# A change to a kernel

A Trainium2 kernel in raw Bass. Each change is traced through the code before it is run; then its result is given, and at the end why.

## The inputs

The reference program's inputs, by name, type and shape:

~~~text
L0_attn_x: float32 [16, 256, 256]
L0_attn_Wq: float32 [2048, 256]
L0_attn_Wk: float32 [512, 256]
L0_attn_Wv: float32 [512, 256]
L0_attn_Wo: float32 [256, 2048]
L0_attn_qn_w: float32 [128]
L0_attn_kn_w: float32 [128]
L0_ffn_gate_w: float32 [256, 768]
L0_ffn_up_w: float32 [256, 768]
L0_ffn_down_w: float32 [768, 256]
L0_ffn_gate_scale: float32 [768]
L0_ffn_up_scale: float32 [768]
L0_ffn_down_scale: float32 [256]
~~~

## The kernel

This version passes the check below. Parts that the changes do not touch are left out, as marked.

~~~python
from contextlib import ExitStack
import numpy as np
import concourse.bass as bass
from concourse import mybir
ALU = mybir.AluOpType
ACT = mybir.ActivationFunctionType
F32 = mybir.dt.float32
F32R = mybir.dt.float32r
BF16 = mybir.dt.bfloat16
I32 = mybir.dt.int32
P = 128
BATCH, T, D = 16, 256, 256
HEADS, KV, DH = 16, 4, 128
GROUP = HEADS // KV
WINDOW = 64
I = 768
KC = D // P
M = I // P
SUB = BATCH * T // P
QKV = (HEADS + 2 * KV) * DH
LN_EPS = 1e-5
RMS_EPS = 1e-6
MASKED = -1e30
# ... lines 24 to 26 left out
class Phase:
    def __init__(self, nc, stack, semaphores, prefix):
        self.nc, self.stack, self.semaphores, self.prefix = nc, stack, semaphores, prefix
    def sb(self, name, shape, dt):
        return self.stack.enter_context(self.nc.sbuf_tensor(self.prefix + name, shape, dt))
    def ps(self, name, shape=(P, 512), dt=F32):
        return self.stack.enter_context(self.nc.psum_tensor(self.prefix + name, list(shape), dt))
    def sem(self, name):
        return self.semaphores.enter_context(self.nc.semaphore(self.prefix + name))
def stand(eng):
    eng.nop(nofuse=True)
def product(pe, out, parts, start=True, stop=True):
    for n, (w, x) in enumerate(parts):
        last = pe.matmul(out, w, x, start=start and n == 0, stop=stop and n == len(parts) - 1,
                         skip_group_check=True)
    return last
def three(w_hi, w_lo, x_hi, x_lo):
    return [(w_hi, x_hi), (w_hi, x_lo), (w_lo, x_hi)]
def ffn_phase(nc, semaphores, keep, prefix, dram=None, out_dram=None):
    TILE = 512
    SUBS = TILE // P
    TILES = BATCH * T // TILE
    GU_AHEAD = 3
    SPLIT = 4
    CH = 512
    RAW = 4
    LOW_AT = {1: [3, 3, 4, 4, 5, 5], TILES - 2: [1, 3, 3, 4, 4, 5, 5], TILES - 1: [1, 2, 2, 3, 3, 4, 4]}
    assert sum(len(steps) for steps in LOW_AT.values()) == (KC * QKV + HEADS * D) // CH
    with ExitStack() as stack:
        ph = Phase(nc, stack, semaphores, prefix)
        w8 = ph.sb("w8", [P, M, 3 * D], F32R)
        stats = ph.sb("stats", [P, SUBS, 6], F32)
        mv = ph.sb("mv", [P, SUBS, 2], F32)
        var = ph.sb("var", [P, SUBS], F32)
        rstd = ph.sb("rstd", [P, SUBS], F32)
        nmr = ph.sb("nmr", [P, SUBS], F32)
        power = ph.sb("power", [P, SUBS], F32)
        y = ph.sb("y", [P, SUBS, D], F32)
        yt_hi = ph.sb("yt_hi", [P, 2, KC, TILE], F32R)
        yt_lo = ph.sb("yt_lo", [P, 2, KC, TILE], F32R)
# ... lines 67 to 72 left out
        if dram:
            raw = ph.sb("raw", [P, RAW, CH], F32)
            raw_loaded = [ph.sem(f"raw_loaded{k}") for k in range(RAW)]
            raw8, magic, q8, over, raw_scale, down_s, wrow, rope_raw = keep.early
            x_loaded = [ph.sem(f"x_loaded{t}") for t in range(TILES)]
            ffn_loaded = [ph.sem(f"ffn_loaded{m}") for m in range(M)]
            scales_loaded = ph.sem("scales_loaded")
            ident_loaded = ph.sem("ident_loaded")
            rope_loaded = ph.sem("rope_loaded")
            mask_loaded = ph.sem("mask_loaded")
            exponent = ph.sem("exponent")
            magic_ready = ph.sem("magic_ready")
            added = ph.sem("added")
            rounded = ph.sem("rounded")
            scaled_over = ph.sem("scaled_over")
            over_ready = ph.sem("over_ready")
            w8_kept = ph.sem("w8_kept")
            scales_ready = ph.sem("scales_ready")
            one_plus = ph.sem("one_plus")
            rope_ready = ph.sem("rope_ready")
            raw_hi = ph.sem("raw_hi")
            raw_split = ph.sem("raw_split")
        def chunks():
            wqkv = dram["wqkv_t"].rearrange("(k p) n -> p k n", p=P)
            wo = dram["wo_t"].rearrange("(h p) n -> p h n", p=P)
            found = []
            for k in range(KC):
                for c in range(QKV // CH):
                    at = slice(c * CH, (c + 1) * CH)
                    found.append((wqkv[:, k, at], keep.wqkv_hi[:, k, at], keep.wqkv_lo[:, k, at]))
            for c in range(HEADS * D // CH):
                at = slice(c * CH, (c + 1) * CH)
                heads = slice(c * CH // D, (c + 1) * CH // D)
                found.append((wo[:, heads, :], keep.wo_hi[:, at], keep.wo_lo[:, at]))
            return found
        gate = [ph.ps(f"gate{k}") for k in range(2)]
        up = [ph.ps(f"up{k}") for k in range(2)]
# ... lines 110 to 133 left out
        stored = ph.sem("stored")
        def wait(eng, sem, value):
            if not isinstance(value, int) or value > 0:
                eng.wait_ge(sem, value)
        def h_place(t, parity, m):
            return (parity * M + m) % SPLIT
        def chunks_of_step(t, m):
            if not dram or not isinstance(t, int):
                return []
            before = sum(len(steps) for tile, steps in LOW_AT.items() if tile < t)
            return [before + n for n, at in enumerate(LOW_AT.get(t, [])) if at == m]
        def pairs(eng, tile):
            tile(0, 0, 0, 2)
            tile(1, 1, 1, 2)
            with eng.Fori(1, TILES // 2 - 1) as pair:
                tile(2 * pair, 0, 2, 2)
                tile(2 * pair + 1, 1, 2, 2)
            tile(TILES - 2, 0, 2, 1)
            tile(TILES - 1, 1, 2, 0)
        def x_of(t):
            return keep.x[:, bass.ds(t * SUBS, SUBS), :]
        with nc.Block() as block:
            @block.tensor
            def _(pe):
                def turn_y(t):
                    pe.wait_ge(y_ready, SUBS * (t + 1))
                    wait(pe, yt_ready, KC * t)
                    for k in range(KC):
                        for s in range(SUBS):
                            last = pe.transpose(turn[k][:, s * P:(s + 1) * P], y[:, s, k * P:(k + 1) * P], keep.ident[:, :])
                        last.then_inc(turned, 1)
                def gate_up(t, parity, m):
                    step = t * M + m
                    if isinstance(t, int) and t == 0:
                        pe.wait_ge(w8_ready, m + 1 if dram else 2)
                    if m == 0:
                        pe.wait_ge(yt_ready, KC * (t + 1))
                    wait(pe, gate_used, step - 1)
                    for a, (bank, ready) in enumerate(((gate[m % 2], gate_ready), (up[m % 2], up_ready))):
                        if a:
                            wait(pe, h_ready, step - 1)
                        parts = []
                        for k in range(KC):
                            w = w8[:, m, a * D + k * P:a * D + (k + 1) * P]
                            parts += [(w, yt_hi[:, parity, k, :]), (w, yt_lo[:, parity, k, :])]
                        product(pe, bank[:, :], parts).then_inc(ready, 1)
                def down(t, parity, m):
                    step = t * M + m
                    pe.wait_ge(h_split, step + 1)
                    place = h_place(t, parity, m)
                    if m == 0:
                        wait(pe, acc_used, 2 * t)
                    w = w8[:, m, 2 * D:]
                    for s in range(SUBS):
                        at = slice(s * P, (s + 1) * P)
                        out = acc[s // 2][:, (s % 2) * D:(s % 2 + 1) * D]
                        last = product(pe, out, [(h_hi[:, place, at], w), (h_lo[:, place, at], w)],
                                       start=(m == 0 and s % 2 == 0), stop=(m == M - 1))
                    last.then_inc(down_done, 1)
                def tile(t, parity, before, after):
                    for m in range(M):
                        if m + GU_AHEAD < M:
                            gate_up(t, parity, m + GU_AHEAD)
                        elif after:
                            gate_up(t + 1, 1 - parity, m + GU_AHEAD - M)
                        down(t, parity, m)
                        if m == 0 and after:
                            turn_y(t + 1)
                if dram:
                    pe.wait_ge(ident_loaded, 16)
                turn_y(0)
                for m in range(GU_AHEAD):
                    gate_up(0, 0, m)
                pairs(pe, tile)
            @block.scalar
            def _(act):
                def normalise(t, subs):
                    act.wait_ge(nmr_ready, t + 1)
                    wait(act, turned, KC * t)
                    for s in subs:
                        act.activation(y[:, s, :], keep.x[:, bass.ds(t * SUBS + s, 1), :].rearrange("p a d -> p (a d)"), ACT.Identity,
                                       bias=nmr[:, s:s + 1], scale=rstd[:, s:s + 1]).then_inc(y_ready, 1)
                def yt_high(t, parity):
                    for k in range(KC):
                        act.wait_ge(turned, KC * t + k + 1)
                        if k == 0:
                            wait(act, up_ready, M * (t - 1))
                        act.activation(yt_hi[:, parity, k, :], turn[k][:, :], ACT.Copy).then_inc(yt_hi_ready, 1)
                def tanh(t, m):
                    step = t * M + m
                    act.wait_ge(gate_ready, step + 1)
                    wait(act, gate_used, step - 1)
                    act.activation(th[:, m % 2, :], gate[m % 2][:, :], ACT.Tanh, scale=keep.gate_half[:, m:m + 1]).then_inc(th_ready, 1)
                def tile(t, parity, before, after):
                    for m in range(M):
                        step = t * M + m
                        if m + 1 < M:
                            tanh(t, m + 1)
                        elif after:
                            tanh(t + 1, 0)
                        act.wait_ge(h_ready, step + 1)
                        wait(act, down_done, step - SPLIT + 1)
                        act.activation(h_hi[:, h_place(t, parity, m), :], h[:, m % 2, :], ACT.Copy).then_inc(h_hi_ready, 1)
                        first = dram and isinstance(t, int) and t == 0
                        if first and m >= M // 2:
                            for k in (2 * m - M, 2 * m - M + 1):
                                act.wait_ge(w8_ready, k + 1)
                                act.activation(keep.w8[:, k, :], w8[:, k, :].bitcast(F32), ACT.Copy).then_inc(w8_kept, 1)
                        for n in chunks_of_step(t, m + 1):
                            if n == 0:
                                act.wait_ge(w8_ready, M)
                                act.wait_ge(scales_ready, 3)
                                act.wait_ge(rope_ready, 8)
                            act.wait_ge(raw_loaded[n % RAW], 16 * (n // RAW + 1))
                            act.activation(chunks()[n][1], raw[:, n % RAW, :], ACT.Copy).then_inc(raw_hi, 1)
                        if m == 2 and after:
                            yt_high(t + 1, 1 - parity)
                        if first and m + GU_AHEAD < M:
                            overflow(m + GU_AHEAD)
                        if m in (4, 5) and after == 2:
                            normalise(t + 2, range(2 * (m - 4), 2 * (m - 3)))
                def overflow(m):
                    act.wait_ge(rounded, m + 1)
                    wait(act, w8_ready, m - 1)
                    act.activation(over[:, m % 2, :], q8[:, m % 2, :], ACT.Copy, scale=F8_OVER).then_inc(scaled_over, 1)
                    act.wait_ge(scaled_over, m + 1)
                    act.activation(over[:, m % 2, :], over[:, m % 2, :], ACT.Copy, scale=0.0).then_inc(over_ready, 1)
                if dram:
                    x_in = dram["x"].rearrange("b (t p) d -> p (b t) d", p=P)
                    def load_x(t):
                        act.dma_start(x_of(t), x_in[:, t * SUBS:(t + 1) * SUBS, :]).then_inc(x_loaded[t], 16)
                    load_x(0)
                    act.dma_start(keep.ident[:, :], dram["ident"]).then_inc(ident_loaded, 16)
                    act.dma_start(raw_scale[:, 0, :], dram["gate_s"]).then_inc(scales_loaded, 16)
                    act.dma_start(raw_scale[:, 1, :], dram["up_s"]).then_inc(scales_loaded, 16)
                    load_x(1)
                    act.dma_start(down_s[:, :], dram["down_s"].partition_broadcast(P)).then_inc(scales_loaded, 16)
                    act.dma_start(wrow[:, 0, :], dram["qn"].partition_broadcast(P)).then_inc(rope_loaded, 16)
                    act.dma_start(wrow[:, 1, :], dram["kn"].partition_broadcast(P)).then_inc(rope_loaded, 16)
                    act.dma_start(rope_raw[:, 0], dram["cos"].rearrange("(t p) d -> p t d", p=P)).then_inc(rope_loaded, 16)
                    act.dma_start(rope_raw[:, 1], dram["sin"].rearrange("(t p) d -> p t d", p=P)).then_inc(rope_loaded, 16)
                    act.dma_start(keep.mask[:, :], dram["mask"]).then_inc(mask_loaded, 16)
                    for t in range(2, TILES):
                        load_x(t)
                    normalise(0, range(SUBS))
                    overflow(0)
                    yt_high(0, 0)
                    overflow(1)
                    overflow(2)
                else:
                    act.activation(w8[:, 0:M // 2, :], keep.w8[:, 0:M // 2, :], ACT.Copy).then_inc(w8_ready, 1)
                    normalise(0, range(SUBS))
                    yt_high(0, 0)
                if dram:
                    act.wait_ge(scales_ready, 3)
                tanh(0, 0)
                normalise(1, range(SUBS))
                pairs(act, tile)
            @block.vector
            def _(dve):
                def statistics(t):
                    wait(dve, nmr_ready, t)
                    if dram and isinstance(t, int) and t < 4:
                        for part in range(t, t + 1 if t < 3 else TILES):
                            dve.wait_ge(x_loaded[part], 16)
                    for s in range(SUBS):
                        dve.bn_stats(stats[:, s, :], keep.x[:, bass.ds(t * SUBS + s, 1), :].rearrange("p a d -> p (a d)")).then_inc(stats_done, 1)
                    for s in range(SUBS):
                        dve.wait_ge(stats_done, SUBS * t + s + 1)
                        stand(dve)
                        dve.bn_aggr(mv[:, s, :], stats[:, s, :]).then_inc(mv_ready, 1)
                def yt_low(t, parity):
                    for k in range(KC):
                        dve.wait_ge(yt_hi_ready, KC * t + k + 1)
                        dve.tensor_tensor(yt_lo[:, parity, k, :], turn[k][:, :], yt_hi[:, parity, k, :].bitcast(F32), ALU.subtract).then_inc(yt_ready, 1)
                def scale_sums(t):
                    dve.wait_ge(down_done, M * (t + 1))
                    wait(dve, x_done, 2 * t)
                    for k in range(2):
                        scale = keep.down_half[:, None, :].broadcast_to([P, 2, D])
                        dve.tensor_tensor(scaled[:, k, :].rearrange("p (s d) -> p s d", d=D), acc[k][:, :].rearrange("p (s d) -> p s d", d=D),
                                          scale, ALU.mult).then_inc(acc_used, 1)
                def tile(t, parity, before, after):
                    for m in range(M):
                        step = t * M + m
                        dve.wait_ge(th_ready, step + 1)
                        dve.scalar_tensor_tensor(gated[:, m % 2, :], th[:, m % 2, :], 1.0, gate[m % 2][:, :], ALU.add, ALU.mult).then_inc(gate_used, 1)
                        dve.wait_ge(up_ready, step + 1)
                        dve.wait_ge(gate_used, step + 1)
                        wait(dve, h_split, step - 1)
                        dve.scalar_tensor_tensor(h[:, m % 2, :], up[m % 2][:, :], keep.gate_up[:, m:m + 1], gated[:, m % 2, :], ALU.mult, ALU.mult).then_inc(h_ready, 1)
                        if m == 1 and before:
                            scale_sums(t - 1)
                        if m == 2 and after:
                            yt_low(t + 1, 1 - parity)
                        if m == 0 and after == 2:
                            statistics(t + 2)
                        first = dram and isinstance(t, int) and t == 0
                        if first and m + GU_AHEAD < M:
                            round_weights(m + GU_AHEAD)
                        if dram and isinstance(t, int) and t == 1 and m == 0:
                            rope_tables()
                        for n in chunks_of_step(t, m):
                            hi, lo = chunks()[n][1:]
                            dve.wait_ge(raw_hi, n + 1)
                            dve.tensor_tensor(lo, raw[:, n % RAW, :], hi.bitcast(F32), ALU.subtract).then_inc(raw_split, 1)
                def round_weights(m):
                    w, mg, q = raw8[:, m, :], magic[:, m % 2, :], q8[:, m % 2, :]
                    dve.wait_ge(ffn_loaded[m], 16 * 3)
                    wait(dve, rounded, m - 1)
                    dve.tensor_scalar(mg.bitcast(I32), w.bitcast(I32), 0x7F800000, None, ALU.bitwise_and).then_inc(exponent, 1)
                    dve.wait_ge(exponent, m + 1)
                    dve.tensor_scalar(mg, mg, F8_MIN_NORMAL, F8_MAGIC, ALU.max, ALU.mult).then_inc(magic_ready, 1)
                    dve.wait_ge(magic_ready, m + 1)
                    dve.tensor_tensor(w, w, mg, ALU.add).then_inc(added, 1)
                    dve.wait_ge(added, m + 1)
                    wait(dve, w8_ready, m - 1)
                    dve.tensor_tensor(q, w, mg, ALU.subtract).then_inc(rounded, 1)
                def scale_tables():
                    dve.wait_ge(scales_loaded, 16 * 3)
                    dve.tensor_scalar(keep.gate_half[:, :], raw_scale[:, 0, :], 0.5, None, ALU.mult).then_inc(scales_ready, 1)
                    dve.scalar_tensor_tensor(keep.gate_up[:, :], raw_scale[:, 0, :], 0.5, raw_scale[:, 1, :], ALU.mult, ALU.mult).then_inc(scales_ready, 1)
                    dve.tensor_scalar(keep.down_half[:, :], down_s[:, :], 0.5, None, ALU.mult).then_inc(scales_ready, 1)
                def rope_tables():
                    dve.wait_ge(rope_loaded, 16 * 4)
                    dve.tensor_scalar(wrow[:, :, :], wrow[:, :, :], 1.0, None, ALU.add).then_inc(one_plus, 1)
                    dve.wait_ge(one_plus, 1)
                    for n in range(2):
                        w = wrow[:, n, :]
                        swapped = w.rearrange("p (s d) -> p s d", s=2)[:, ::-1, :]
                        for t in range(2):
                            dve.tensor_tensor(keep.rope[:, n, 0, t, :], rope_raw[:, 0, t, :], w, ALU.mult).then_inc(rope_ready, 1)
                            dve.tensor_tensor(keep.rope[:, n, 1, t, :].rearrange("p (s d) -> p s d", s=2),
                                              rope_raw[:, 1, t, :].rearrange("p (s d) -> p s d", s=2), swapped, ALU.mult).then_inc(rope_ready, 1)
                if dram:
                    statistics(0)
                    round_weights(0)
                    scale_tables()
                    round_weights(1)
                    yt_low(0, 0)
                    round_weights(2)
                    statistics(1)
                    dve.wait_ge(scales_ready, 3)
                else:
                    dve.tensor_copy(w8[:, M // 2:, :], keep.w8[:, M // 2:, :]).then_inc(w8_ready, 1)
                    statistics(0)
                    statistics(1)
                    yt_low(0, 0)
                pairs(dve, tile)
                scale_sums(TILES - 1)
            @block.gpsimd
            def _(pool):
                def rstd_of(t):
                    pool.wait_ge(mv_ready, SUBS * (t + 1))
                    wait(pool, y_ready, SUBS * t)
                    stand(pool)
                    pool.tensor_scalar(var[:, :], mv[:, :, 1], 1.0, LN_EPS, ALU.mult, ALU.add).then_inc(var_ready, 1)
                    pool.wait_ge(var_ready, t + 1)
                    pool.tensor_tensor(rstd[:, :], var[:, :], power[:, :], ALU.pow).then_inc(rstd_ready, 1)
                    pool.wait_ge(rstd_ready, t + 1)
                    pool.tensor_tensor(nmr[:, :], mv[:, :, 0], rstd[:, :], ALU.mult).then_inc(mr_ready, 1)
                    pool.wait_ge(mr_ready, t + 1)
                    stand(pool)
                    pool.tensor_scalar(nmr[:, :], nmr[:, :], -1.0, 1.0, ALU.mult, ALU.mult).then_inc(nmr_ready, 1)
                def finish_weights(m):
                    pool.wait_ge(over_ready, m + 1)
                    pool.tensor_tensor(w8[:, m, :], q8[:, m % 2, :], over[:, m % 2, :], ALU.add).then_inc(w8_ready, 1)
                def add_to_x(t, k):
                    pool.wait_ge(acc_used, 2 * t + k + 1)
                    at = keep.x[:, bass.ds(t * SUBS + 2 * k, 2), :].rearrange("p s d -> p (s d)")
                    pool.tensor_tensor(at, at, scaled[:, k, :], ALU.add).then_inc(x_done, 1)
                def tile(t, parity, before, after):
                    for m in range(M):
                        step = t * M + m
                        pool.wait_ge(h_hi_ready, step + 1)
                        place = h_place(t, parity, m)
                        pool.tensor_tensor(h_lo[:, place, :], h[:, m % 2, :], h_hi[:, place, :].bitcast(F32), ALU.subtract).then_inc(h_split, 1)
                        if dram and isinstance(t, int) and t == 0 and m + GU_AHEAD < M:
                            finish_weights(m + GU_AHEAD)
                        if m in (1, 2) and before:
                            add_to_x(t - 1, m - 1)
                        if m == 3 and after == 2:
                            rstd_of(t + 2)
                pool.memset(power[:, :], -0.5).then_inc(power_set, 1)
                pool.wait_ge(power_set, 1)
                rstd_of(0)
                if dram:
                    for m in range(GU_AHEAD):
                        finish_weights(m)
                rstd_of(1)
                pairs(pool, tile)
                add_to_x(TILES - 1, 0)
                add_to_x(TILES - 1, 1)
            @block.sync
            def _(sp):
                if dram:
                    gate_w = dram["gate_w"].rearrange("(k p) (m i) -> m p k i", p=P, i=P)
                    up_w = dram["up_w"].rearrange("(k p) (m i) -> m p k i", p=P, i=P)
                    down_w = dram["down_w"].rearrange("(m p) d -> m p d", p=P)
                    for m in range(M):
                        three_w = raw8[:, m, :].rearrange("p (a k i) -> p a k i", a=3, k=KC)
                        sp.dma_start(three_w[:, 0], gate_w[m]).then_inc(ffn_loaded[m], 16)
                        sp.dma_start(three_w[:, 1], up_w[m]).then_inc(ffn_loaded[m], 16)
                        sp.dma_start(raw8[:, m, 2 * D:], down_w[m]).then_inc(ffn_loaded[m], 16)
                    for n, (src, _hi, _lo) in enumerate(chunks()):
                        if n >= RAW:
                            sp.wait_ge(raw_split, n - RAW + 1)
                        place = raw[:, n % RAW, :]
                        if n >= KC * QKV // CH:
                            place = place.rearrange("p (h n) -> p h n", n=D)
                        sp.dma_start(place, src).then_inc(raw_loaded[n % RAW], 16)
                    sp.wait_ge(mask_loaded, 16)
                if out_dram is not None:
                    view = out_dram.rearrange("b (t p) d -> p (b t) d", p=P)
                    with sp.Fori(0, TILES) as t:
                        sp.wait_ge(x_done, 2 * t + 2)
                        sp.dma_start(view[:, bass.ds(t * SUBS, SUBS), :], x_of(t)).then_inc(stored, 16)
                    sp.wait_ge(stored, 16 * TILES)
RING = 7
def stages(b, g):
    if not isinstance(b, int):
        return True, True, True, True
    n, end = KV * b + g, KV * BATCH
    return n < end, n + 1 < end, 1 <= n <= end, n >= 2
def fills_of_batch(b):
    fills = []
    for g in range(KV if b < BATCH else 2):
        here, ahead, turns, sums = stages(b, g)
        two = [0, 1]
# ... lines 463 to 466 left out
        fills += [(what, g, part) for what, parts, used in order if used for part in parts]
    return fills
BEFORE = [("Y", KV - 2, 0), ("K", KV - 2, 0), ("K", KV - 2, 1)] + [(what, KV - 1, t) for what in "JTQ" for t in range(2)]
FIRST, STEADY, LAST, AFTER = (fills_of_batch(b) for b in (0, 1, BATCH - 1, BATCH))
assert len(STEADY) % RING == 0 and FIRST[-RING:] == STEADY[-RING:]
class Fills:
    def __init__(self, b):
        self.b = b
        at = b if isinstance(b, int) else 1
        steady = len(BEFORE) + len(FIRST)
        self.own = {-1: BEFORE, 0: FIRST, BATCH - 1: LAST, BATCH: AFTER}.get(at, STEADY)
        self.former = {-1: [], 0: BEFORE, BATCH: LAST}.get(at, STEADY)
        self.start = {-1: 0, 0: len(BEFORE), BATCH: steady + len(LAST)}.get(at, steady)
    def bank(self, what, g, part):
        return (self.start + self.own.index((what, g, part))) % RING
    def contents_before(self, what, g, part):
        n = self.own.index((what, g, part)) - RING
        if n >= 0:
            return self.own[n], self.b
        return (self.former[n], self.b - 1) if self.former else None
def attention_phase(nc, semaphores, keep):
    QB = T // P
    SPAN = [P, P + WINDOW]
    SPANS = sum(SPAN)
    BLOCKS = 3
    HW = GROUP * P
    K_AT, V_AT = HEADS * DH, (HEADS + KV) * DH
    with ExitStack() as stack:
        ph = Phase(nc, stack, semaphores, "a_")
# ... lines 496 to 581 left out
        out_used = ph.sem("out_used")
        def wait(eng, sem, value):
            if not isinstance(value, int) or value > 0:
                eng.wait_ge(sem, value)
        def batches(eng, slot):
            def batch(b):
                for g in range(KV):
                    slot(b, g)
            batch(0)
            with eng.Fori(1, BATCH - 1) as b:
                batch(b)
            batch(BATCH - 1)
            slot(BATCH, 0)
            slot(BATCH, 1)
        def x_sub(b, t):
            return keep.x[:, bass.ds(b * QB + t, 1), :].rearrange("p a d -> p (a d)")
        def by_head(ap):
            return ap.rearrange("p (h d) -> p h d", h=GROUP)
        def halves(ap):
            return ap.rearrange("p (h s d) -> p h s d", h=GROUP, s=2)
        with nc.Block() as block:
            @block.tensor
            def _(pe):
# ... lines 605 to 615 left out
                def begin(f, what, g, part):
                    before = f.contents_before(what, g, part)
                    if before:
                        (what0, g0, part0), b0 = before
                        pe.wait_ge(*readers[what0](b0, g0, part0))
                    return ring[f.bank(what, g, part)]
                def turn_y(f):
                    b = f.b + 1
                    bank = begin(f, "Y", KV - 2, 0)
                    pe.wait_ge(y_ready, QB * (b + 1))
                    for k in range(KC):
                        for t in range(QB):
                            last = pe.transpose(bank[:, k * T + t * P:k * T + (t + 1) * P], y[:, t, k * P:(k + 1) * P], keep.ident[:, :])
                    last.then_inc(y_turned, 1)
                def project(f, what, g, b, at, done, subs=range(QB)):
                    for t in subs:
                        bank = begin(f, what, g, t)
                        pe.wait_ge(yt_ready, b + 1)
                        parts = []
                        for k in range(KC):
                            tok = slice(t * P, (t + 1) * P)
                            parts += three(yt_hi[:, k, tok], yt_lo[:, k, tok], keep.wqkv_hi[:, k, at:at + HW], keep.wqkv_lo[:, k, at:at + HW])
                        product(pe, bank[:, :], parts).then_inc(done, 1)
                def turn_heads(bank, src, done):
                    for h in range(GROUP):
                        at = slice(h * P, (h + 1) * P)
                        last = pe.transpose(bank[:, at], src[:, at], keep.ident[:, :])
                    last.then_inc(done, 1)
                def turn_q(f, g, subs=range(QB)):
                    for t in subs:
                        bank = begin(f, "Q", g, t)
                        pe.wait_ge(q_added, QB * (KV * f.b + g + 1) + t + 1)
                        turn_heads(bank, q_cos[:, t, :], q_turned)
                def turn_k(f):
                    for t in range(QB):
                        bank = begin(f, "T", KV - 1, t)
                        pe.wait_ge(k_normed, QB * (f.b + 1) + t + 1)
                        turn_heads(bank, k_cos[:, t, :], k_turned)
# ... lines 654 to 666 left out
                def turn_probs(f, g, h):
                    bank = begin(f, "P", g, h)
                    pe.wait_ge(prob_ready, QB * (GROUP * (KV * f.b + g - 1) + h + 1))
                    for k in range(BLOCKS):
                        last = pe.transpose(bank[:, k * P:(k + 1) * P], prob[:, h, k * P:(k + 1) * P], keep.ident[:, :])
                    last.then_inc(p_turned, 1)
                def context(f, g):
                    n = KV * f.b + g - 2
                    v_at = slice((g - 2) % KV * DH, ((g - 2) % KV + 1) * DH)
                    pe.wait_ge(pt_ready, GROUP * (n + 1))
                    pe.wait_ge(v_ready, QB * (f.b + 1) if g >= 2 else QB * f.b)
                    for t in range(QB):
                        bank = begin(f, "C", g, t)
# ... lines 680 to 743 left out
            def _(act):
                def normalise(b):
                    act.wait_ge(nmr_ready, b + 1)
                    wait(act, y_turned, b)
                    for t in range(QB):
                        act.activation(y[:, t, :], x_sub(b, t), ACT.Identity, bias=nmr[:, t:t + 1], scale=rstd[:, t:t + 1]).then_inc(y_ready, 1)
                def squares_of(bank, t, ss, done):
                    for h in range(GROUP):
                        at = slice(h * P, (h + 1) * P)
                        act.activation(squares[:, t, at], bank[:, at], ACT.Square, accum_out=ss[:, t, h:h + 1]).then_inc(done, 1)
                def square_k(f):
                    b = f.b + 1
                    wait(act, k_rs_ready, b)
                    wait(act, q_squared, GROUP * QB * KV * b)
                    for t in range(QB):
                        act.wait_ge(k_sin_done, QB * b + t + 1)
                        squares_of(ring[f.bank("K", KV - 2, t)], t, k_ss, k_squared)
                def square_q(f, g, subs=range(QB)):
                    n = KV * f.b + g + 1
                    if 0 in subs:
                        wait(act, q_rs_ready, n)
                        wait(act, q_squared, GROUP * QB * n)
                        if g == KV - 1:
                            act.wait_ge(k_squared, GROUP * QB * (f.b + 2))
                    for t in subs:
                        act.wait_ge(q_sin_done, QB * n + t + 1)
                        squares_of(ring[f.bank("J", g, t)], t, q_ss, q_squared)
# ... lines 771 to 782 left out
                def high_y(f):
                    b = f.b + 1
                    act.wait_ge(y_turned, b + 1)
                    wait(act, q_projected, QB * KV * b)
                    act.activation(yt_hi[:, :, :], ring[f.bank("Y", KV - 2, 0)][:, :].rearrange("p (k t) -> p k t", k=KC), ACT.Copy).then_inc(yt_hi_ready, 1)
                def high_k(f):
                    b = f.b + 1
                    wait(act, scored, GROUP * KV * b)
                    for t in range(QB):
                        act.wait_ge(k_turned, QB * b + t + 1)
                        act.activation(kt_hi[:, :, t * P:(t + 1) * P], by_head(ring[f.bank("T", KV - 1, t)][:, :]), ACT.Copy).then_inc(kt_hi_ready, 1)
                def high_v(f):
                    wait(act, ctx_summed, QB * KV * f.b)
                    for t in range(QB):
                        act.wait_ge(v_projected, QB * f.b + t + 1)
                        act.activation(v_hi[:, t, :], ring[f.bank("V", 1, t)][:, :], ACT.Copy).then_inc(v_hi_ready, 1)
                def high_q(f, g, subs=range(QB)):
                    n = KV * f.b + g + 1
                    wait(act, scored, GROUP * n)
                    for t in subs:
                        act.wait_ge(q_turned, QB * n + t + 1)
                        act.activation(qt_hi[:, t, :], ring[f.bank("Q", g, t)][:, :], ACT.Copy).then_inc(qt_hi_ready, 1)
                def high_p(f, g, h):
                    n = KV * f.b + g - 1
                    act.wait_ge(p_turned, GROUP * n + h + 1)
                    wait(act, ctx_summed, QB * n)
                    act.activation(pt_hi[:, :, h * P:(h + 1) * P],
                                   ring[f.bank("P", g, h)][:, 0:BLOCKS * P].rearrange("p (k q) -> p k q", k=BLOCKS), ACT.Copy).then_inc(pt_hi_ready, 1)
                def high_c(f, g):
                    n = KV * f.b + g - 2
                    for t in range(QB):
                        act.wait_ge(ctx_summed, QB * n + t + 1)
                        wait(act, projected, QB * (n - 1) + t + 1)
                        act.activation(ctx_hi[:, t, :], ring[f.bank("C", g, t)][:, :], ACT.Copy).then_inc(ctx_hi_ready, 1)
# ... lines 817 to 856 left out
            def _(dve):
                def statistics(b):
                    wait(dve, nmr_ready, b)
                    for t in range(QB):
                        dve.bn_stats(stats[:, t, :], x_sub(b, t)).then_inc(stats_done, 1)
                    for t in range(QB):
                        dve.wait_ge(stats_done, QB * b + t + 1)
                        stand(dve)
                        dve.bn_aggr(mv[:, t, :], stats[:, t, :]).then_inc(mv_ready, 1)
                def rope(bank, table, t, by_cos, by_sin, cos_done, sin_done):
                    cos = keep.rope[:, table, 0, t, :]
                    sin = keep.rope[:, table, 1, t, :].rearrange("p (s d) -> p s d", s=2)
                    dve.tensor_tensor(by_head(by_cos[:, t, :]), by_head(bank[:, :]), cos[:, None, :].broadcast_to([P, GROUP, P]), ALU.mult).then_inc(cos_done, 1)
                    dve.tensor_tensor(halves(by_sin[:, t, :]), halves(bank[:, :])[:, :, ::-1, :],
                                      sin[:, None, :, :].broadcast_to([P, GROUP, 2, P // 2]), ALU.mult).then_inc(sin_done, 1)
                def rope_k(f):
                    b = f.b + 1
                    for t in range(QB):
                        dve.wait_ge(k_projected, QB * b + t + 1)
                        wait(dve, k_turned, QB * (b - 1) + t + 1)
                        rope(ring[f.bank("K", KV - 2, t)], 1, t, k_cos, k_sin, k_cos_done, k_sin_done)
                def rope_q(f, g, t):
                    n = KV * f.b + g + 1
                    dve.wait_ge(q_projected, QB * n + t + 1)
                    wait(dve, q_turned, QB * (n - 1) + t + 1)
                    rope(ring[f.bank("J", g, t)], 0, t, q_cos, q_sin, q_cos_done, q_sin_done)
# ... lines 883 to 898 left out
                def invert_totals(n, heads):
                    for h in heads:
                        dve.wait_ge(exp_done, QB * (GROUP * n + h + 1))
                        wait(dve, prob_ready, QB * (GROUP * (n - 1) + h + 1))
                        dve.reciprocal(inverse[:, h, :], total[:, h, :]).then_inc(inverse_ready, 1)
                def low(dst, hi, src, done):
                    dve.tensor_tensor(dst, src, hi.bitcast(F32), ALU.subtract).then_inc(done, 1)
                def low_y(f):
                    dve.wait_ge(yt_hi_ready, f.b + 2)
                    low(yt_lo[:, :, :], yt_hi[:, :, :], ring[f.bank("Y", KV - 2, 0)][:, :].rearrange("p (k t) -> p k t", k=KC), yt_ready)
                def low_k(f):
                    for t in range(QB):
                        at = slice(t * P, (t + 1) * P)
                        dve.wait_ge(kt_hi_ready, QB * (f.b + 1) + t + 1)
                        low(kt_lo[:, :, at], kt_hi[:, :, at], by_head(ring[f.bank("T", KV - 1, t)][:, :]), kt_ready)
                def low_v(f):
                    for t in range(QB):
                        dve.wait_ge(v_hi_ready, QB * f.b + t + 1)
                        low(v_lo[:, t, :], v_hi[:, t, :], ring[f.bank("V", 1, t)][:, :], v_ready)
                def low_q(f, g, subs=range(QB)):
                    n = KV * f.b + g + 1
                    for t in subs:
                        dve.wait_ge(qt_hi_ready, QB * n + t + 1)
                        low(qt_lo[:, t, :], qt_hi[:, t, :], ring[f.bank("Q", g, t)][:, :], qt_ready)
                def low_p(f, g, h):
                    at = slice(h * P, (h + 1) * P)
                    dve.wait_ge(pt_hi_ready, GROUP * (KV * f.b + g - 1) + h + 1)
                    low(pt_lo[:, :, at], pt_hi[:, :, at], ring[f.bank("P", g, h)][:, 0:BLOCKS * P].rearrange("p (k q) -> p k q", k=BLOCKS), pt_ready)
                def low_c(f, g):
                    n = KV * f.b + g - 2
                    for t in range(QB):
                        dve.wait_ge(ctx_hi_ready, QB * n + t + 1)
                        low(ctx_lo[:, t, :], ctx_hi[:, t, :], ring[f.bank("C", g, t)][:, :], ctx_ready)
                def add_output(b):
                    dve.wait_ge(projected, QB * KV * (b + 1))
                    at = keep.x[:, bass.ds(b * QB, QB), :].rearrange("p t d -> p (t d)")
                    dve.tensor_tensor(at, out[:, :], at, ALU.add).then_inc(out_used, 1)
# ... lines 936 to 985 left out
                def rstd_of(b):
                    pool.wait_ge(mv_ready, QB * (b + 1))
                    wait(pool, y_ready, QB * b)
                    stand(pool)
                    pool.tensor_scalar(var[:, :], mv[:, :, 1], 1.0, LN_EPS, ALU.mult, ALU.add).then_inc(var_ready, 1)
                    pool.wait_ge(var_ready, b + 1)
                    pool.tensor_tensor(rstd[:, :], var[:, :], power[:, 0, 0:QB], ALU.pow).then_inc(rstd_ready, 1)
                    pool.wait_ge(rstd_ready, b + 1)
                    pool.tensor_tensor(nmr[:, :], mv[:, :, 0], rstd[:, :], ALU.mult).then_inc(mr_ready, 1)
                    pool.wait_ge(mr_ready, b + 1)
                    stand(pool)
                    pool.tensor_scalar(nmr[:, :], nmr[:, :], -1.0, 1.0, ALU.mult, ALU.mult).then_inc(nmr_ready, 1)
                def add_k(b, t):
                    pool.wait_ge(k_sin_done, QB * b + t + 1)
                    pool.tensor_tensor(k_cos[:, t, :], k_cos[:, t, :], k_sin[:, t, :], ALU.add).then_inc(k_added, 1)
                def rs_of_k(b):
                    pool.wait_ge(k_squared, GROUP * QB * (b + 1))
                    stand(pool)
                    pool.tensor_scalar(k_ms[:, :, :], k_ss[:, :, :], 1.0 / DH, RMS_EPS, ALU.mult, ALU.add).then_inc(k_ms_ready, 1)
                    pool.wait_ge(k_ms_ready, b + 1)
                    pool.tensor_tensor(k_rs[:, :, :], k_ms[:, :, :], power[:, :, :], ALU.pow).then_inc(k_rs_ready, 1)
                def scale_k(b, t):
                    pool.wait_ge(k_rs_ready, b + 1)
                    pool.wait_ge(k_added, QB * b + t + 1)
                    pool.tensor_tensor(by_head(k_cos[:, t, :]), by_head(k_cos[:, t, :]), k_rs[:, t, :, None].broadcast_to([P, KV, DH]), ALU.mult).then_inc(k_normed, 1)
                def add_q(n, t):
                    pool.wait_ge(q_sin_done, QB * n + t + 1)
                    pool.tensor_tensor(q_cos[:, t, :], q_cos[:, t, :], q_sin[:, t, :], ALU.add).then_inc(q_added, 1)
                def norm_q(n, parity):
                    pool.wait_ge(q_squared, GROUP * QB * (n + 1))
                    stand(pool)
                    pool.tensor_scalar(q_ms[:, :, :], q_ss[:, :, :], 1.0, DH * RMS_EPS, ALU.mult, ALU.add).then_inc(q_ms_ready, 1)
                    pool.wait_ge(q_ms_ready, n + 1)
                    wait(pool, exp_done, QB * GROUP * (n - 1))
                    pool.tensor_tensor(q_rs[:, parity, :, :], q_ms[:, :, :], power[:, :, :], ALU.pow).then_inc(q_rs_ready, 1)
                def scale_probs(n, heads):
                    for h in heads:
                        pool.wait_ge(inverse_ready, GROUP * n + h + 1)
                        stand(pool)
                        for t in range(QB):
                            to = BLOCKS * P if t else P
                            at = prob[:, h, to - SPAN[t]:to]
                            pool.tensor_scalar(at, at, inverse[:, h, t:t + 1], 1.0, ALU.mult, ALU.mult).then_inc(prob_ready, 1)
# ... lines 1029 to 1065 left out
class Kept:
    def __init__(self, nc, stack):
        def sb(name, shape, dt):
            return stack.enter_context(nc.sbuf_tensor(name, shape, dt))
        self.x = sb("x", [P, SUB, D], F32)
        with ExitStack() as early:
            self.early = [early.enter_context(nc.sbuf_tensor(name, shape, F32)) for name, shape in (
# ... lines 1073 to 1084 left out
        self.mask = sb("mask", [P, 2 * P + WINDOW], F32)
def build(nc, dram, out):
    with ExitStack() as stack:
        keep = Kept(nc, stack)
        ffn_phase(nc, stack, keep, "f_", dram=dram)
        attention_phase(nc, stack, keep)
        ffn_phase(nc, stack, keep, "g_", out_dram=out)
# ... lines 1092 to 1094 left out
    cos, sin = np.cos(freqs), np.sin(freqs)
# ... lines 1096 to 1103 left out
def kernel(L0_attn_x, L0_attn_Wq, L0_attn_Wk, L0_attn_Wv, L0_attn_Wo, L0_attn_qn_w, L0_attn_kn_w,
# ... lines 1105 to 1117 left out
    arrays, dram = {}, {}
    for name, a in given.items():
        a = np.ascontiguousarray(a)
        arrays[f"in_{name}"] = a
        dram[name] = nc.dram_tensor(f"in_{name}", a.shape, mybir.dt.from_np(a.dtype), kind="ExternalInput").ap()
    out = nc.dram_tensor("out", (BATCH, T, D), F32, kind="ExternalOutput").ap()
# ... lines 1124 to 1126 left out
~~~

## The check

Each version is built for the chip and then run in the instruction-level simulator with its race detector on. The run must end, and the outputs must be finite and agree with the reference within bounds. A version can fail by a data race, a semaphore race, a deadlock, NaN or inf, wrong values, a read of memory that it has not written, or a refusal by the build. The simulator fills memory that was never written with NaN and refuses most reads of bytes that still belong to an earlier tile.

## Change 1, to the kernel above

~~~diff
--- before.py
+++ after.py
@@ -48,6 +48,7 @@
     TILES = BATCH * T // TILE
     GU_AHEAD = 3
     SPLIT = 4
+    EARLY = 4
     CH = 512
     RAW = 4
     LOW_AT = {1: [3, 3, 4, 4, 5, 5], TILES - 2: [1, 3, 3, 4, 4, 5, 5], TILES - 1: [1, 2, 2, 3, 3, 4, 4]}
@@ -77,6 +78,7 @@
             x_loaded = [ph.sem(f"x_loaded{t}") for t in range(TILES)]
             ffn_loaded = [ph.sem(f"ffn_loaded{m}") for m in range(M)]
             scales_loaded = ph.sem("scales_loaded")
+            down_s_loaded = ph.sem("down_s_loaded")
             ident_loaded = ph.sem("ident_loaded")
             rope_loaded = ph.sem("rope_loaded")
             mask_loaded = ph.sem("mask_loaded")
@@ -137,6 +139,8 @@
                 eng.wait_ge(sem, value)
         def h_place(t, parity, m):
             return (parity * M + m) % SPLIT
+        def norm_late(t):
+            return bool(dram) and isinstance(t, int) and t == 0
         def chunks_of_step(t, m):
             if not dram or not isinstance(t, int):
                 return []
@@ -152,6 +156,9 @@
             tile(TILES - 1, 1, 2, 0)
         def x_of(t):
             return keep.x[:, bass.ds(t * SUBS, SUBS), :]
+        def load_x(eng, t):
+            x_in = dram["x"].rearrange("b (t p) d -> p (b t) d", p=P)
+            eng.dma_start(x_of(t), x_in[:, t * SUBS:(t + 1) * SUBS, :]).then_inc(x_loaded[t], 16)
         with nc.Block() as block:
             @block.tensor
             def _(pe):
@@ -248,9 +255,11 @@
                             act.activation(chunks()[n][1], raw[:, n % RAW, :], ACT.Copy).then_inc(raw_hi, 1)
                         if m == 2 and after:
                             yt_high(t + 1, 1 - parity)
-                        if first and m + GU_AHEAD < M:
-                            overflow(m + GU_AHEAD)
-                        if m in (4, 5) and after == 2:
+                        if first and m + EARLY < M:
+                            overflow(m + EARLY)
+                        if m == 5 and after == 2 and norm_late(t):
+                            normalise(t + 2, range(SUBS))
+                        elif m in (4, 5) and after == 2 and not norm_late(t):
                             normalise(t + 2, range(2 * (m - 4), 2 * (m - 3)))
                 def overflow(m):
                     act.wait_ge(rounded, m + 1)
@@ -259,33 +268,22 @@
                     act.wait_ge(scaled_over, m + 1)
                     act.activation(over[:, m % 2, :], over[:, m % 2, :], ACT.Copy, scale=0.0).then_inc(over_ready, 1)
                 if dram:
-                    x_in = dram["x"].rearrange("b (t p) d -> p (b t) d", p=P)
-                    def load_x(t):
-                        act.dma_start(x_of(t), x_in[:, t * SUBS:(t + 1) * SUBS, :]).then_inc(x_loaded[t], 16)
-                    load_x(0)
+                    load_x(act, 0)
                     act.dma_start(keep.ident[:, :], dram["ident"]).then_inc(ident_loaded, 16)
                     act.dma_start(raw_scale[:, 0, :], dram["gate_s"]).then_inc(scales_loaded, 16)
                     act.dma_start(raw_scale[:, 1, :], dram["up_s"]).then_inc(scales_loaded, 16)
-                    load_x(1)
-                    act.dma_start(down_s[:, :], dram["down_s"].partition_broadcast(P)).then_inc(scales_loaded, 16)
-                    act.dma_start(wrow[:, 0, :], dram["qn"].partition_broadcast(P)).then_inc(rope_loaded, 16)
-                    act.dma_start(wrow[:, 1, :], dram["kn"].partition_broadcast(P)).then_inc(rope_loaded, 16)
-                    act.dma_start(rope_raw[:, 0], dram["cos"].rearrange("(t p) d -> p t d", p=P)).then_inc(rope_loaded, 16)
-                    act.dma_start(rope_raw[:, 1], dram["sin"].rearrange("(t p) d -> p t d", p=P)).then_inc(rope_loaded, 16)
-                    act.dma_start(keep.mask[:, :], dram["mask"]).then_inc(mask_loaded, 16)
-                    for t in range(2, TILES):
-                        load_x(t)
+                    load_x(act, 1)
                     normalise(0, range(SUBS))
                     overflow(0)
                     yt_high(0, 0)
-                    overflow(1)
-                    overflow(2)
+                    for m in range(1, EARLY):
+                        overflow(m)
                 else:
                     act.activation(w8[:, 0:M // 2, :], keep.w8[:, 0:M // 2, :], ACT.Copy).then_inc(w8_ready, 1)
                     normalise(0, range(SUBS))
                     yt_high(0, 0)
                 if dram:
-                    act.wait_ge(scales_ready, 3)
+                    act.wait_ge(scales_ready, 2)
                 tanh(0, 0)
                 normalise(1, range(SUBS))
                 pairs(act, tile)
@@ -308,6 +306,8 @@
                         dve.tensor_tensor(yt_lo[:, parity, k, :], turn[k][:, :], yt_hi[:, parity, k, :].bitcast(F32), ALU.subtract).then_inc(yt_ready, 1)
                 def scale_sums(t):
                     dve.wait_ge(down_done, M * (t + 1))
+                    if dram and isinstance(t, int) and t == 0:
+                        dve.wait_ge(scales_ready, 3)
                     wait(dve, x_done, 2 * t)
                     for k in range(2):
                         scale = keep.down_half[:, None, :].broadcast_to([P, 2, D])
@@ -326,11 +326,11 @@
                             scale_sums(t - 1)
                         if m == 2 and after:
                             yt_low(t + 1, 1 - parity)
-                        if m == 0 and after == 2:
+                        if m == (4 if norm_late(t) else 0) and after == 2:
                             statistics(t + 2)
                         first = dram and isinstance(t, int) and t == 0
-                        if first and m + GU_AHEAD < M:
-                            round_weights(m + GU_AHEAD)
+                        if first and m + EARLY < M:
+                            round_weights(m + EARLY)
                         if dram and isinstance(t, int) and t == 1 and m == 0:
                             rope_tables()
                         for n in chunks_of_step(t, m):
@@ -350,11 +350,12 @@
                     wait(dve, w8_ready, m - 1)
                     dve.tensor_tensor(q, w, mg, ALU.subtract).then_inc(rounded, 1)
                 def scale_tables():
-                    dve.wait_ge(scales_loaded, 16 * 3)
+                    dve.wait_ge(scales_loaded, 16 * 2)
                     dve.tensor_scalar(keep.gate_half[:, :], raw_scale[:, 0, :], 0.5, None, ALU.mult).then_inc(scales_ready, 1)
                     dve.scalar_tensor_tensor(keep.gate_up[:, :], raw_scale[:, 0, :], 0.5, raw_scale[:, 1, :], ALU.mult, ALU.mult).then_inc(scales_ready, 1)
+                def rope_tables():
+                    dve.wait_ge(down_s_loaded, 16)
                     dve.tensor_scalar(keep.down_half[:, :], down_s[:, :], 0.5, None, ALU.mult).then_inc(scales_ready, 1)
-                def rope_tables():
                     dve.wait_ge(rope_loaded, 16 * 4)
                     dve.tensor_scalar(wrow[:, :, :], wrow[:, :, :], 1.0, None, ALU.add).then_inc(one_plus, 1)
                     dve.wait_ge(one_plus, 1)
@@ -371,9 +372,10 @@
                     scale_tables()
                     round_weights(1)
                     yt_low(0, 0)
-                    round_weights(2)
+                    for m in range(2, EARLY):
+                        round_weights(m)
                     statistics(1)
-                    dve.wait_ge(scales_ready, 3)
+                    dve.wait_ge(scales_ready, 2)
                 else:
                     dve.tensor_copy(w8[:, M // 2:, :], keep.w8[:, M // 2:, :]).then_inc(w8_ready, 1)
                     statistics(0)
@@ -408,17 +410,17 @@
                         pool.wait_ge(h_hi_ready, step + 1)
                         place = h_place(t, parity, m)
                         pool.tensor_tensor(h_lo[:, place, :], h[:, m % 2, :], h_hi[:, place, :].bitcast(F32), ALU.subtract).then_inc(h_split, 1)
-                        if dram and isinstance(t, int) and t == 0 and m + GU_AHEAD < M:
-                            finish_weights(m + GU_AHEAD)
+                        if dram and isinstance(t, int) and t == 0 and m + EARLY < M:
+                            finish_weights(m + EARLY)
                         if m in (1, 2) and before:
                             add_to_x(t - 1, m - 1)
-                        if m == 3 and after == 2:
+                        if m == (4 if norm_late(t) else 3) and after == 2:
                             rstd_of(t + 2)
                 pool.memset(power[:, :], -0.5).then_inc(power_set, 1)
                 pool.wait_ge(power_set, 1)
                 rstd_of(0)
                 if dram:
-                    for m in range(GU_AHEAD):
+                    for m in range(EARLY):
                         finish_weights(m)
                 rstd_of(1)
                 pairs(pool, tile)
@@ -435,6 +437,16 @@
                         sp.dma_start(three_w[:, 0], gate_w[m]).then_inc(ffn_loaded[m], 16)
                         sp.dma_start(three_w[:, 1], up_w[m]).then_inc(ffn_loaded[m], 16)
                         sp.dma_start(raw8[:, m, 2 * D:], down_w[m]).then_inc(ffn_loaded[m], 16)
+                        if m == GU_AHEAD:
+                            sp.dma_start(down_s[:, :], dram["down_s"].partition_broadcast(P)).then_inc(down_s_loaded, 16)
+                            load_x(sp, 2)
+                    for t in range(3, TILES):
+                        load_x(sp, t)
+                    sp.dma_start(wrow[:, 0, :], dram["qn"].partition_broadcast(P)).then_inc(rope_loaded, 16)
+                    sp.dma_start(wrow[:, 1, :], dram["kn"].partition_broadcast(P)).then_inc(rope_loaded, 16)
+                    sp.dma_start(rope_raw[:, 0], dram["cos"].rearrange("(t p) d -> p t d", p=P)).then_inc(rope_loaded, 16)
+                    sp.dma_start(rope_raw[:, 1], dram["sin"].rearrange("(t p) d -> p t d", p=P)).then_inc(rope_loaded, 16)
+                    sp.dma_start(keep.mask[:, :], dram["mask"]).then_inc(mask_loaded, 16)
                     for n, (src, _hi, _lo) in enumerate(chunks()):
                         if n >= RAW:
                             sp.wait_ge(raw_split, n - RAW + 1)
~~~

### Trace

1. The diff, in order.
   - New constant `EARLY = 4`; new semaphore `down_s_loaded`.
   - New `norm_late(t)`, true only for `dram` and integer tile 0. `load_x(eng, t)` moves out to the phase's scope.
   - ACT tile: `overflow(m + EARLY)` replaces `overflow(m + GU_AHEAD)`. In tile 0, `normalise(2)` runs whole at m=5.
   - ACT prologue: DMAs only x0, ident, two scales and x1; `overflow` 1..3; `scales_ready` wait drops from 3 to 2.
   - DVE: `scale_sums(0)` waits `scales_ready` 3; in tile 0 `statistics(2)` moves to m=4; `round_weights(m + EARLY)`; `down_half` moves into `rope_tables`; `scales_loaded` becomes 32; the prologue rounds 0..3.
   - Pool: `finish_weights` 0..3 in the prologue, then m+4 in the tile; `rstd_of(2)` at m=4.
   - SP: loads `down_s`, x2..x7, `wrow`, `rope_raw` and the mask.

2. Coverage of the weights. M = 768/128 = 6. The prologue covers 0..3 on DVE, ACT and Pool. Tile 0 covers 4 at m=0 and 5 at m=1, since `m + EARLY < M` stops at m=1. Each weight is done once on each engine, so the counts `rounded`, `scaled_over`, `over_ready` and `w8_ready` still match `m + 1`.

3. Can the fourth prologue item overwrite a live slot? `round_weights(3)` writes `magic[:, 1]` after `wait(dve, rounded, m - 1)`, value 2, which is the subtract that last read that slot. It writes `q8[:, 1]` after `w8_ready` 2, so `finish_weights(1)` has read it. `overflow(3)` waits `rounded` 4 and `w8_ready` 2 before it writes `over[:, 1]`. Items 4 and 5 wait `w8_ready` 3 and 4. No slot is reused early.

4. Can the prologue block?
   - DVE: statistics 0, round 0, tables, round 1, `yt_low(0)`, round 2, round 3, statistics 1.
   - ACT: normalise 0, overflow 0, `yt_high(0)`, overflow 1, 2, 3.
   - Pool: `rstd_of(0)`, finish 0..3, `rstd_of(1)`.
   - Round 2 needs `w8_ready` 1, from overflow 0 (`rounded` 1) and finish 0. `yt_low(0)` needs `yt_high(0)`, which needs `turned` from PE; PE needs `y_ready` 4 from normalise 0. Round 3 needs `w8_ready` 2, from overflow 1 and finish 1, both waiting only on rounds already issued.
   - `statistics(1)` waits `nmr_ready` 1, from `rstd_of(0)`. `rstd_of(1)` needs `mv_ready` 8 and `y_ready` 4. The chain ends.

5. Tile 0, m=0. PE `gate_up(3)` waits `w8_ready` 4 (prologue), `gate_used` 2 and `h_ready` 2. Those come from DVE at m=1, after its `round_weights(4)`, which waits `ffn_loaded[4]` 48, `rounded` 3 and `w8_ready` 3, all independent of PE's position. ACT m=0 issues tanh(1), converts h, then overflow 4 waits `rounded` 5 from that round. DVE m=1 needs `th_ready` 2, which precedes overflow 4, and `up_ready` 2 from the PE prologue. Pool m=0 does `h_split` 1, then finish 4 after `over_ready` 5. PE then passes `down(0)`. No cycle.

6. m=1 and m=2. PE `gate_up(4)` waits `w8_ready` 5, given by Pool m=0. `gate_up(5)` at m=2 waits 6, given by Pool m=1 through DVE round 5 and ACT overflow 5. Round 5's wait on `w8_ready` 4 is met by the prologue. The DVE m=2 work needed by `gate_up(4)` (`gate_used` 3, `h_ready` 3) uses gate and up for m=2, issued in the PE prologue. This holds.

7. The later normalisation in tile 0. DVE m=4 issues h, then `statistics(2)`: `nmr_ready` 2 and `x_loaded[2]`. Pool m=4 first waits `h_hi_ready` 5; ACT m=4 gives it from `h_ready` 5, which DVE issued before the statistics. `rstd_of(2)` then waits `mv_ready` 12 and `y_ready` 8. ACT m=5 issues tanh(1,0) and h_hi, then waits `nmr_ready` 3 and `turned` 4; PE's `turn_y(1)` came at m=0. PE needs `y_ready` 12 only at tile 1, m=0. All four sub-blocks are produced once, so 12 is reached.

8. Do stats, mv, rstd, nmr or y meet an old reader? `statistics(2)` waits `nmr_ready` 2, past the Pool reads of mv. `rstd_of(2)` waits `y_ready` 8, past ACT's reads of rstd and nmr. y is rewritten only after `turned` 4. Every one is closed by a value.

9. A middle trip: inside `Fori` the tile number is not an integer, so `norm_late` is False and statistics, rstd and normalise stay at m=0, m=3 and m=4,5. In tile 1 it is also False. In the `g_` phase `dram` is None and `bool(dram)` is False. The last two tiles have `after` below 2, so none of these branches run.

10. Is x read before its new load lands? x1 is waited by `statistics(1)`, x2 by `statistics(2)`. In tile 1 `statistics(3)` runs `range(3, TILES)` and waits x3..x7, each on its own semaphore at 16. ACT's normalise follows through `mv_ready` and `nmr_ready`; Pool's `add_to_x` follows DVE's `acc_used`. The Trainium skill's DMA engines page says completion is not FIFO per issuing engine and that the full 16 marks landed data; none of these waits relies on queue order.

11. The split scale tables. `scales_loaded` now has exactly two DMAs, and the wait is 32. ACT's first use of `gate_half` needs increment 1 and waits 2. DVE's first use of `gate_up` needs increment 2 and waits 2. `down_half` is the third increment, all three from DVE in program order, so no other increment can meet a wait of 2 in its place.

12. Is `down_half` written before its first read? Tile 1, m=0 on DVE calls `rope_tables()`, which waits `down_s_loaded` 16 and writes it. `scale_sums(0)` follows at tile 1, m=1 and waits `scales_ready` 3. The Trainium skill's VectorE page warns that a same-engine read after write is not safe by itself; this wait covers it. Later `scale_sums` follow that wait on the same queue.

13. The early buffers are released to kept tensors whose exact list is left out. The printed guard before the first chunk write is `w8_ready` 6, `scales_ready` 3, `rope_ready` 8, at tile 1, m=2 on ACT. The third `scales_ready` is now the `down_s` read itself, and the eighth `rope_ready` comes after `rope_loaded` 64, so late landings of `down_s`, `wrow` and `rope_raw` precede the guard. DVE's low parts wait `raw_hi`. DVE gives both at m=0, so ACT does not block.

14. SP. All the moved DMAs come before the first `raw_split` wait (n=4), so none depends on chunk progress. The final `mask_loaded` wait stays. The queue change adds no cast, and the operands are the old DRAM-to-SBUF pairs. One semaphore is added, far from 256 by the printed names, the 256 on the core, of which some are reserved. `load_x` reads `x_loaded` only under `dram`.

15. Weighing. No step left a fault. The riskiest new access is the read of `keep.down_half` in `scale_sums(0)`, closed by `dve.wait_ge(scales_ready, 3)` after `rope_tables` in tile 1, m=0. The next is the reuse of early memory after late DMAs, closed by ACT's three waits at n == 0. The forecast is that the version passes; the remaining doubt lies in the left-out allocation lines.

Verdict before the run: it passes the check (chance of passing: 92 in 100).

### Result

The version passed the check.

## Why change 1 passed

A near version failed with a semaphore race:

~~~text
SemaphoreRace: DVE (I-1413) waits for semaphore $118 f_scales_loaded >= 32, which can be met by Activation (I-876) (incremented it to 16), Activation (I-877) (incremented it to 32) and also by Activation (I-877) (incremented it to 32), SP (I-2292) (incremented it to 48): on hardware the wait may pass after either.
~~~

From that version to this one (the hunks that bear on the fault; 8 others are left out):

~~~diff
--- before.py
+++ after.py
@@ -78,4 +79,5 @@
             ffn_loaded = [ph.sem(f"ffn_loaded{m}") for m in range(M)]
             scales_loaded = ph.sem("scales_loaded")
+            down_s_loaded = ph.sem("down_s_loaded")
             ident_loaded = ph.sem("ident_loaded")
             rope_loaded = ph.sem("rope_loaded")
@@ -349,5 +355,5 @@
                     dve.scalar_tensor_tensor(keep.gate_up[:, :], raw_scale[:, 0, :], 0.5, raw_scale[:, 1, :], ALU.mult, ALU.mult).then_inc(scales_ready, 1)
                 def rope_tables():
-                    dve.wait_ge(scales_loaded, 16 * 3)
+                    dve.wait_ge(down_s_loaded, 16)
                     dve.tensor_scalar(keep.down_half[:, :], down_s[:, :], 0.5, None, ALU.mult).then_inc(scales_ready, 1)
                     dve.wait_ge(rope_loaded, 16 * 4)
@@ -432,5 +439,5 @@
                         sp.dma_start(raw8[:, m, 2 * D:], down_w[m]).then_inc(ffn_loaded[m], 16)
                         if m == GU_AHEAD:
-                            sp.dma_start(down_s[:, :], dram["down_s"].partition_broadcast(P)).then_inc(scales_loaded, 16)
+                            sp.dma_start(down_s[:, :], dram["down_s"].partition_broadcast(P)).then_inc(down_s_loaded, 16)
                             load_x(sp, 2)
                     for t in range(3, TILES):
~~~

The easiest place to break is DVE's `dve.wait_ge(scales_loaded, 16 * 2)`, which must mean that both `raw_scale` loads have landed.

In the near version SP's `down_s` load also incremented `scales_loaded`. Nothing orders that SP DMA with the wait or with ACT's two loads. The message names the result: DVE's wait for 32 can be met by ACT's I-876 and I-877, or with SP's I-2292 among the increments. The value 32 then no longer says which transfers finished.

Here the `down_s` load uses `.then_inc(down_s_loaded, 16)`, and `rope_tables` waits `dve.wait_ge(down_s_loaded, 16)`. `scales_loaded` keeps exactly two increments of 16, so 32 is its full total. The kernel before the change also put three loads on it, but its only wait was `16 * 3`, the full total, so no subset could meet it.

The deciding rule comes from the message: a wait must not be satisfiable by different increments. The Trainium skill's DMA page supports it: increments arrive piecemeal from up to 16 engines, and in-flight DMAs that share a semaphore can fill each other's count. Moving the `down_half` work is covered by `dve.wait_ge(scales_ready, 3)` in `scale_sums(0)`. Behaviour on a chip: not run.

The trace in hindsight. The forecast was right. Step 11 decided it: "`scales_loaded` now has exactly two DMAs, and the wait is 32", which is the property that the near version lacked. Step 15 ranked the `down_half` read and the early memory as riskier and did not name the shared count. Step 14's "far from 256 by the printed names" and step 13's view of the early buffers partly rest on left-out lines. The pass settles in the simulator the doubt over reuse of early memory and shows that the prologue with `EARLY = 4` ends.

To carry over. When one wait on a shared DMA semaphore is split into a smaller wait and a later one, and a load moves to another queue, check that every increment that a wait does not count is ordered after that wait or after the increments that it counts; otherwise give the moved load its own semaphore.
